# A change to a kernel

A Trainium2 kernel in raw Bass. Each change is traced through the code before it is run; then its result is given, and at the end why.

## The inputs

From the reference program:

~~~python
kernel_name = 'mk_conv_seq_d4_conv_nchw16_r4_045031'
~~~

The reference program's inputs, by name, type and shape:

~~~text
x: float32 [16, 16, 32, 32]
L0_conv_pn_g: float32 [1024]
L0_conv_pn_b: float32 [1024]
L0_conv_Wqk_p: float32 [1024, 2048]
L0_conv_Wv_p: float32 [1024, 1024]
L0_conv_conv_p_w: float32 [128, 1, 3, 3]
L0_conv_conv_p_b: float32 [128]
L0_conv_Wout_p: float32 [1024, 1024]
L0_conv_pln_g: float32 [1024]
L0_conv_pln_b: float32 [1024]
L0_conv_Wqk_w: float32 [1024, 2048]
L0_conv_wn_g: float32 [16384]
L0_conv_wn_b: float32 [16384]
L0_conv_Wv_w: float32 [16384, 1024]
L0_conv_conv_w_w: float32 [128, 1, 3, 3]
L0_conv_conv_w_b: float32 [128]
L0_conv_Wout_w: float32 [1024, 16384]
L1_conv_w1: float32 [16, 16, 3, 3]
L1_conv_b1: float32 [16]
L1_conv_w2: float32 [16, 16, 3, 3]
L1_conv_b2: float32 [16]
L2_conv_w1: float32 [16, 16, 3, 3]
L2_conv_b1: float32 [16]
L2_conv_w2: float32 [16, 16, 3, 3]
L2_conv_b2: float32 [16]
L3_conv_alpha_param: float32 []
L3_conv_beta_param: float32 []
~~~

## The kernel

This version passes the check below. Parts that the changes do not touch are left out, as marked.

~~~python
from contextlib import ExitStack
import concourse.bass as bass
from concourse import mybir
F32 = mybir.dt.float32
FR = mybir.dt.float32r
ALU = mybir.AluOpType
ACT = mybir.ActivationFunctionType
AX = mybir.AxisListType
P = 128
B, C, S = 16, 16, 32
HEADS = 8
PS = 8
PPW = S // PS
TOK = B * PPW * PPW
PD = PS * PS * C
WD = S * S * C
DH = PD // HEADS
KC = PD // P
TT = TOK // P
NBLK = TT * HEADS
BL = B // TT
G = 4
RG = S // G
WP = S + 2
ROWF = WP * B
ROW = S * B
NSLOT = 4
SLOTF = KC * 1024
PREFIX = ["q", "V0", "V1", "k", "V2", "V3", "V4", "v", "V5", "V6", "V7", "wq", "wk", "o"]
NV = WD // P // KC
NO = WD // 1024
V_FIRST = 8
STEPS = 10
NCH = 4
CC = C // NCH
HALF = ROW // 2
SLOTS = STEPS * NCH
LOOP_FROM = NCH + 3
LOOPS = (SLOTS + 1 - LOOP_FROM) // NCH
LOOP_END = LOOP_FROM + NCH * LOOPS
LN_EPS, D_EPS, DT = 1e-5, 1e-6, 0.01
LN2 = 0.6931471805599453
NCONV = 4
WB = 8
WAVES = S // WB
NPIECE = 4
QUAD = 32
def columns(w, layer):
    return (0 if w == 0 else WB * w - 1 - layer), (S if w == WAVES - 1 else WB * (w + 1) - 1 - layer)
def convs_after(s):
    if s == NO - 1:
        return [(WAVES - 1, layer) for layer in range(NCONV)]
    return [(w, s - G + 1 - G * w) for w in range(WAVES - 1) if 0 <= s - G + 1 - G * w < NCONV]
def halo_rows(eng, copy, shifts, w, layer, source, waits, halo_sem):
    a_, b_ = columns(w, layer)
    src, halo = source
    at = slice(a_ * B, b_ * B)
    cols = lambda part, g0, g1, dw: src[part, g0:g1, a_ + dw:b_ + dw, :].rearrange("p g w b -> p g (w b)")
    for semaphore, count in waits:
        eng.wait_ge(semaphore, count)
    for dw in shifts:
        copy(halo[dw * QUAD:(dw + 1) * QUAD, 1:G, at], cols(slice(P - QUAD, P), 0, G - 1, dw)).then_inc(halo_sem, 1)
    for n, dw in enumerate(shifts):
        eng.wait_ge(halo_sem, (w * NCONV + layer) * 2 * len(shifts) + n + 1)
        copy(halo[dw * QUAD:dw * QUAD + C, 0:G - 1, at], cols(slice(0, C), 1, G, dw)).then_inc(halo_sem, 1)
def pairs_done(w, layer, h):
    return (w * NCONV // 2 + layer // 2) * 2 + h + 1
PARAMS = [("pn_g", KC), ("pn_b", KC), ("pln_g", KC), ("pln_b", KC), ("wn_g", P), ("wn_b", P),
          ("cp_w", 9), ("cp_b", 1), ("cw_w", KC), ("cw_b", KC), ("conv_b", NCONV), ("alpha", 1), ("beta", 1),
          ("ident", P), ("mask", P), ("pool", P)]
COL, _at = {}, 0
for _n, _w in PARAMS:
    COL[_n] = (_at, _at + _w)
    _at += _w
NPARAM = _at
UX = ((1, "SV"), (-1, "-SV"))
UY = ((0, "2DV"), (1, "DV"), (-1, "DV"))
UXY = ((2, "DS"), (1, "2DS"), (-1, "-2DS"), (-2, "-DS"))
UYY = ((0, "6DD"), (1, "4DD"), (-1, "4DD"), (2, "DD"), (-2, "DD"))
UXX = ((0, "-2SS"), (2, "SS"), (-2, "SS"))
MATS = ["SV", "-SV", "DV", "2DV", "SS", "-2SS", "DS", "2DS", "-2DS", "-DS", "DD", "4DD", "6DD"]
NF = (S - 2) * B
EDGE_BANK = (3, 4, 0, 1)
NVM = 2 * len(MATS) * P
def build(nc, x_patch, x_window, x_conv, params, wqk_p, wv_p, wout_p, wqk_w, wv_w, wout_w,
          conv_band, conv_halo, vmats, edge, out):
    with ExitStack() as ctx:
        def sb(name, cols):
            return ctx.enter_context(nc.sbuf_tensor(name, [P, cols], F32))
        def sem(name):
            return ctx.enter_context(nc.semaphore(name))
        with ExitStack() as shared:
            vmr = shared.enter_context(nc.sbuf_tensor("vmr", [P, NVM], FR))
            u_parts = shared.enter_context(nc.sbuf_tensor("u_parts", [P, 2 * NCH * ROWF], FR))
        ring = sb("ring", NSLOT * SLOTF)
        prm = sb("prm", NPARAM)
# ... lines 97 to 100 left out
        reg_b = sb("reg_b", 2048)
# ... lines 102 to 107 left out
        bank = ctx.enter_context(nc.psum_tensor("bank", [P, 8, 512], F32))
        def par(name):
            a, b = COL[name]
            return prm[:, a:b]
# ... lines 112 to 128 left out
        at = [0]
        def sm(cols):
            at[0] += cols
            return small[:, at[0] - cols:at[0]]
        rstd_p, patch_part, patch_part2 = (reg_c[:, n * TOK:(n + 1) * TOK] for n in range(1, 4))
        wsum, wsq_sum, wrstd, pl_sum, pl_sq_sum, pl_rstd = (sm(B) for _ in range(6))
        pl = sm(KC * B)
        pl_sq = reg_f[:, 0:KC * B]
        pln = sm(KC * 2 * B)
        negmax, psum_exp, pinv = sm(NBLK), sm(NBLK), sm(NBLK)
        logit, lmax, wexp, wwt, omd, fct, line, ds, nds = (sm(2) for _ in range(9))
        eps_ln = sm(1)
        dst = sm(TOK // 4)
        wft = sm(KC * 2 * B)
        ld_patch, ld_prm, ld_win, ld_img = sem("ld_patch"), sem("ld_prm"), sem("ld_win"), sem("ld_img")
        ld_slot = [sem(f"ld_slot{r}") for r in range(NSLOT)]
        ld_band, ld_vm = sem("ld_band"), sem("ld_vm")
        pe = {n: sem("pe_" + n) for n in (
            "slot_used", "patch_mean", "patch_var", "win_mean", "pool", "win_var", "pl_mean", "pl_var", "qkv",
            "scores", "vt", "pt", "attn", "out", "ds", "conv", "fld1", "fld2", "edge", "chunk")}
        ve = {n: sem("ve_" + n) for n in (
            "order", "consts", "patch_part", "patch_centred", "fl", "win_sums", "win_centred", "win_sq_sums", "xw", "pl_sums",
            "pl_sq_sums", "pln", "negmax", "prob", "pf", "dsl", "stage", "conv", "bank_turn", "img",
            "clip1", "clip2", "num", "slope", "outer", "cross", "kh", "cliph", "diff", "clipd", "u", "pad", "fin", "halo", "u_in")}
        ac = {n: sem("ac_" + n) for n in (
            "order", "patch_sq", "patch_std", "fl", "win_sq", "win_std", "pl_std", "qkv", "vt", "exp", "pt", "rows",
            "wwk", "wv", "conv", "p2", "sqr", "lnw", "psq", "w15", "lnd", "inv", "beta", "x3", "hi", "halo", "u_in")}
        po = {n: sem("po_" + n) for n in ("zero", "stat", "bandz", "pick", "vm", "padz", "lo", "cxy", "m", "absum", "hn")}
        ld_last, st_out = [sem(f"ld_last{n}") for n in range(NPIECE)], sem("st_out")
        block = ctx.enter_context(nc.Block())
        stat = reg_e
        STATF = KC * B + B
        stat_v = [reg_e[:, 1024 + m * STATF:1024 + (m + 1) * STATF] for m in range(4)]
        CB = (RG + 2) * C
        bands = reg_c[:, 0:3 * NCONV * CB].rearrange("p (m n) -> p m n", n=CB)
        hmats = xw[:, 0:2 * NCONV * P].rearrange("p (m n) -> p m n", n=P)
        halo_of = {0: reg_e[:, :].rearrange("p (g n) -> p g n", g=G), 1: reg_f[:, :].rearrange("p (g n) -> p g n", g=G)}
        def halo_source(layer):
            return (xa4, halo_of[0]) if layer % 2 == 0 else (xb4, halo_of[1])
        def halo_waits(w, layer):
            if layer == 0:
                return [(ve["stage"], G * (w + 1)), (po["zero"], 4)]
            before = ve if layer % 2 == 0 else ac
            return [(before["conv"], pairs_done(w, layer - 1, 1))]
        la = [NVM + 2 * NCH * ROWF]
        def arena(cols):
            la[0] += cols
            return ring[:, la[0] - cols:la[0]]
        u = [reg_a[:, x * ROWF:(x + 1) * ROWF] for x in range(3)] + [reg_g[:, 0:ROWF]]
        u3 = lambda c: u[c].rearrange("p (w b) -> p w b", b=B)
        x3 = arena(NCH * ROW).rearrange("p (x n) -> p x n", x=NCH)
        edge_m = arena(P)
        dual = lambda cols: [arena(cols) for _ in range(2)]
        u_hi = [u_parts[:, c * ROWF:(c + 1) * ROWF] for c in range(NCH)]
        u_lo = [u_parts[:, (NCH + c) * ROWF:(NCH + c + 1) * ROWF] for c in range(NCH)]
        u_in = lambda c: u[c][:, B:(S + 1) * B]
        u_half = lambda c, half: u[c][:, B + half * HALF:B + (half + 1) * HALF]
        vm = ring[:, la[0]:la[0] + NVM]
        fld = dual(5 * NF)
        p2, cxy, mxy, slope = dual(NF), dual(NF), dual(NF), dual(NF)
        ab, abs_ = dual(2 * NF), dual(NF)
        num = dual(2 * NF)
        lnw, den = dual(NF), dual(2 * NF)
        kh = dual(2 * NF)
        hb, dif = ([reg_b[:, n * NF:(n + 1) * NF] for n in ns] for ns in ((0, 1), (2, 3)))
        assert la[0] <= NSLOT * SLOTF
        def bank_set(q):
            return 5 - 5 * q
        def fields_in(q, n, m=1):
            return bank[:, bank_set(q) + n:bank_set(q) + n + m, 0:NF]
        def mat(name, first):
            n = MATS.index(name) + (0 if first else len(MATS))
            return vmr[:, n * P:(n + 1) * P]
        def slot_ready(eng, k):
            eng.wait_ge(ld_slot[k % NSLOT], 16 * (k // NSLOT + 1))
        k0 = len(PREFIX)
        k1 = k0 + NV - V_FIRST
        U_PREFIX = V_FIRST + 2
        U_V = U_PREFIX + NV - V_FIRST
        U_ALL = U_V + NO
# ... lines 209 to 218 left out
        def _(sp):
            sp.dma_start(reg_a[:, :], x_patch).then_inc(ld_patch, 16)
            sp.dma_start(xw[:, 0:P * B], x_window).then_inc(ld_win, 16)
            vslot = 0
            for k, kind in enumerate(PREFIX + ["V"] * NSLOT):
                if k >= NSLOT:
                    sp.wait_ge(*released[k - NSLOT])
                if kind in ("q", "k"):
                    n0 = 0 if kind == "q" else PD
                    src = wqk_p.rearrange("(p k) n -> p k n", k=KC)[:, :, n0:n0 + PD]
                elif kind == "v":
                    src = wv_p.rearrange("(p k) n -> p k n", k=KC)
                elif kind == "o":
                    src = wout_p.rearrange("(h d) n -> d h n", d=DH)
                elif kind in ("wq", "wk"):
                    src = wqk_w[("wq", "wk").index(kind)].rearrange("p (k n) -> p k n", k=KC)
                else:
                    src = wv_w[vslot].rearrange("p (k n) -> p k n", k=KC)
                    vslot += 1
                sp.dma_start(slot[k % NSLOT], src).then_inc(ld_slot[k % NSLOT], 16)
            with sp.Fori(1, (NV - V_FIRST) // NSLOT) as i:
                for m in range(NSLOT):
                    sp.wait_ge(pe["slot_used"], i * NSLOT + (U_PREFIX + m - NSLOT + 1))
                    r = (k0 + m) % NSLOT
                    sp.dma_start(ring[:, r * SLOTF:(r + 1) * SLOTF], wv_w[i * NSLOT + (V_FIRST + m)]).then_inc(ld_slot[r], 16)
            with sp.Fori(0, NO // NSLOT - 1) as i:
                for m in range(NSLOT):
                    sp.wait_ge(pe["slot_used"], i * NSLOT + (U_V + m - NSLOT + 1))
                    r = (k1 + m) % NSLOT
                    sp.dma_start(ring[:, r * SLOTF:(r + 1) * SLOTF], wout_w[i * NSLOT + m]).then_inc(ld_slot[r], 16)
            for s_ in range(NO - NSLOT, NO):
                sp.wait_ge(pe["slot_used"], U_V + s_ - NSLOT + 1)
                r = (k1 + s_) % NSLOT
                if s_ < NO - 1:
                    sp.dma_start(ring[:, r * SLOTF:(r + 1) * SLOTF], wout_w[s_]).then_inc(ld_slot[r], 16)
            for n in range(NPIECE):
                sp.dma_start(ring[:, r * SLOTF + n * SLOTF // NPIECE:r * SLOTF + (n + 1) * SLOTF // NPIECE],
                             wout_w[NO - 1, :, n * SLOTF // NPIECE:(n + 1) * SLOTF // NPIECE]).then_inc(ld_last[n], 16)
            sp.wait_ge(pe["slot_used"], U_ALL)
            sp.dma_start(vm, vmats).then_inc(ld_vm, 16)
            sp.dma_start(edge_m, edge).then_inc(ld_vm, 16)
            for x in range(NCH):
                sp.wait_ge(ve["fin"], x + 1)
                sp.dma_start(out[x * P:(x + 1) * P, :], x3[:, x, :]).then_inc(st_out, 16)
            sp.wait_ge(st_out, 16 * NCH)
        @block.tensor
        def _(te):
            def used(ins):
                ins.then_inc(pe["slot_used"], 1)
            def all_sum(dst, src, ready, value, signal):
                te.wait_ge(ready, value)
                te.matmul(dst, ones[:, :], src, start=True, stop=True).then_inc(pe[signal], 1)
            def project_t(k, first, between=None):
                slot_ready(te, k)
# ... lines 273 to 286 left out
            def thin(k, lhs, b_, n0, start, stop, pieces=False):
                for c in range(KC):
                    if pieces and c % (KC // NPIECE) == 0:
                        te.wait_ge(ld_last[c // (KC // NPIECE)], 16)
                    for j in range(4):
                        ins = te.matmul(bank[32 * j:32 * j + 32, b_, n0:n0 + 256], lhs(c),
                                        slot[k % NSLOT][:, c, 256 * j:256 * j + 256],
                                        start=start and c == 0, stop=stop and c == KC - 1, skip_group_check=True)
                return ins
            def v_slot(s):
                k = PREFIX.index(f"V{s}")
                slot_ready(te, k)
                used(thin(k, lambda c: xw[:, (s * KC + c) * B:(s * KC + c) * B + 2 * B], 7, 0, s == 0, False))
# ... lines 300 to 306 left out
            def window_sums():
                te.wait_ge(ve["patch_centred"], 1)
                all_sum(bank[:, 0, 0:B], wsq_sum, ve["win_sq_sums"], 1, "win_var")
                all_sum(bank[:, 1, 0:B], pl_sum, ve["pl_sums"], 1, "pl_mean")
# ... lines 311 to 386 left out
            def conv(w, layer):
                a_, b_ = columns(w, layer)
                src, halo = halo_source(layer)
                out_ = lambda g: bank[:, g, 0:(b_ - a_) * B]
                for g in range(G):
                    if layer % 2:
                        te.wait_ge(ac["conv"], pairs_done(w, layer - 1, g // 2))
                    elif layer:
                        te.wait_ge(ve["conv"], pairs_done(w, layer - 1, g // 2))
                    elif w:
                        te.wait_ge(ve["conv"], pairs_done(w - 1, NCONV - 1, g // 2))
                    for dw in range(3):
                        te.matmul(out_(g), bands[:, layer * 3 + dw, C:C + P],
                                  src[:, g, a_ + dw:b_ + dw, :], start=(dw == 0), stop=False)
                te.wait_ge(ac["halo"], 2 * (w * NCONV + layer + 1))
                te.wait_ge(ve["halo"], 4 * (w * NCONV + layer + 1))
                for g in range(G):
                    te.matmul(out_(g), hmats[0:6 * C, layer + (NCONV if g == G - 1 else 0), :], halo[0:6 * C, g, a_ * B:b_ * B],
                              start=False, stop=True).then_inc(pe["conv"], 1)
            def chunk_rows(x, g, half):
                w0 = half * S // 2
                return te.matmul(bank[QUAD * g:QUAD * (g + 1), 4 + x, (1 - half) * HALF:(2 - half) * HALF],
                                 pick[:, x * QUAD:(x + 1) * QUAD],
                                 xa4[:, g, 1 + w0:1 + w0 + S // 2, :], start=True, stop=True, skip_group_check=True)
            for s_ in range(NO):
# ... lines 412 to 416 left out
                if s_ == NO - 1:
                    te.wait_ge(po["pick"], 1)
                    te.wait_ge(ve["conv"], pairs_done(WAVES - 2, NCONV - 1, 1))
                    for x in range(NCH):
                        te.wait_ge(ve["bank_turn"], NO + x + 1)
# ... lines 422 to 424 left out
                for w, layer in convs_after(s_):
# ... lines 426 to 429 left out
                    conv(w, layer)
            te.wait_ge(ac["u_in"], NCH)
            for h in range(2):
                te.wait_ge(ve["conv"], pairs_done(WAVES - 1, NCONV - 1, h))
                for x in range(NCH):
                    for g in (2 * h, 2 * h + 1):
                        ins = chunk_rows(x, g, 1)
                    if h:
                        ins.then_inc(pe["chunk"], 1)
            def stencil(dst, part, first, terms, high):
                p3 = part.rearrange("p (w b) -> p w b", b=B)
                for n, (off, m) in enumerate(terms):
                    last = te.matmul(dst[:, 0:NF], mat(m, first), p3[:, 2 + off:S + off, :],
                                     start=(high and n == 0), stop=(not high and n == len(terms) - 1))
                return last
            def fields(k, c, first, reuse):
                b1 = bank_set((c + 1) % 2)
                if first and c == 0:
                    te.wait_ge(ac["u_in"], NCH + 2)
                    te.wait_ge(ve["u_in"], 2)
                te.wait_ge(ac["hi"], k)
                if reuse:
                    te.wait_ge(ve["kh"], k - 2)
                for n, terms in enumerate((UX, UY, UXY)):
                    stencil(bank[:, b1 + n, :], u_hi[c], first, terms, True)
# ... lines 455 to 458 left out
                if reuse or c:
                    te.wait_ge(ve["clip2"], k - 1)
                for n, terms in enumerate((UYY, UXX)):
                    stencil(bank[:, 3 + n, :], u_hi[c], first, terms, True)
# ... lines 463 to 467 left out
                fields(c + 1, c, True, c >= 2)
            with te.Fori(1, STEPS) as i:
                for c in range(NCH):
                    fields(i * NCH + (c + 1), c, False, True)
            for x in range(NCH):
                if x < 2:
                    te.wait_ge(ve["clip2"], SLOTS)
                else:
                    te.wait_ge(ve["kh"], SLOTS - 1)
                te.wait_ge(ve["pad"], SLOTS - NCH + x + 1)
                te.matmul(bank[:, EDGE_BANK[x], :], edge_m, u_in(x), start=True, stop=True).then_inc(pe["edge"], 1)
        @block.vector
        def _(v):
            n_order = [0]
            def then(ins):
                n_order[0] += 1
                ins.then_inc(ve["order"], 1)
                v.wait_ge(ve["order"], n_order[0])
            def kb(row, k):
                return row.unsqueeze(1).to_broadcast([P, k, row.shape[1]])
# ... lines 488 to 498 left out
            then(v.tensor_scalar(mean, bank[:, 0, 0:TOK], 1.0 / PD, None, ALU.mult))
            v.tensor_tensor(fl, fl, kb(mean, KC), ALU.subtract).then_inc(ve["patch_centred"], 1)
            for w2 in range(2):
                ins = v.tensor_reduce(reg_g[:, w2 * 256:(w2 + 1) * 256],
# ... lines 503 to 518 left out
            v.wait_ge(pe["pool"], 1)
            v.tensor_tensor(xwk, xwk, kb(wsum, P), ALU.subtract).then_inc(ve["win_centred"], 1)
            for q in range(4):
                then(v.tensor_copy(pl[32 * q:32 * q + 32, :], bank[32 * q:32 * q + 32, 3, q * P:(q + 1) * P]))
# ... lines 523 to 536 left out
            then(v.tensor_tensor(xwk, xwk, par("wn_g").unsqueeze(2).to_broadcast([P, P, B]), ALU.mult))
            v.tensor_tensor(xwk, xwk, par("wn_b").unsqueeze(2).to_broadcast([P, P, B]), ALU.add).then_inc(ve["xw"], 1)
            v.wait_ge(ac["pl_std"], 1)
            then(v.reciprocal(pl_rstd, pl_rstd))
            then(v.tensor_tensor(pl3, pl3, kb(pl_rstd, KC), ALU.mult))
            then(v.tensor_tensor(pl3, pl3, par("pln_g").unsqueeze(2).to_broadcast([P, KC, B]), ALU.mult))
            v.tensor_tensor(pln.rearrange("p (k b) -> p k b", b=2 * B)[:, :, 0:B], pl3,
                            par("pln_b").unsqueeze(2).to_broadcast([P, KC, B]), ALU.add).then_inc(ve["pln"], 1)
            for n in range(4):
                v.wait_ge(pe["scores"], n + 1)
                if n == 0:
                    v.wait_ge(ac["qkv"], 12)
                then(v.scalar_tensor_tensor(prob[:, 4 * n:4 * n + 4, :],
                                            bank[:, n, :].rearrange("p (i k) -> p i k", k=P), DH ** -0.5,
                                            kb(par("mask"), 4), ALU.mult, ALU.add))
            v.tensor_reduce(negmax, prob, AX.X, ALU.max, negate=True).then_inc(ve["negmax"], 1)
            v.wait_ge(ac["vt"], 4)
            then(v.tensor_scalar(reg_g[:, :], reg_f[:, :], par("cp_w")[:, 4:5], par("cp_b"), ALU.mult, ALU.add))
# ... lines 555 to 588 left out
            v.wait_ge(pe["slot_used"], U_PREFIX)
            v.wait_ge(ac["wwk"], 1)
            qk = reg_b[:, 256:512]
            then(v.tensor_tensor(qk, bank[:, 6, 0:256], reg_b[:, 0:256], ALU.mult))
            then(v.tensor_reduce(logit, qk.rearrange("p (h d) -> p h d", h=2), AX.X, ALU.add))
            then(v.tensor_scalar(logit, logit, DH ** -0.5, None, ALU.mult))
            then(v.tensor_reduce(lmax, logit.unsqueeze(2), AX.X, ALU.max))
            v.tensor_tensor(logit, logit, lmax, ALU.subtract).then_inc(ve["dsl"], 1)
            v.wait_ge(ac["wwk"], 2)
            then(v.tensor_reduce(lmax, wexp.unsqueeze(2), AX.X, ALU.add))
            then(v.reciprocal(lmax, lmax))
# ... lines 600 to 609 left out
            then(v.tensor_scalar(reg_b[:, 0:64], ones[:, 0:64], ds[:, 0:1], None, ALU.mult))
            v.tensor_scalar(reg_b[:, 64:128], ones[:, 0:64], ds[:, 1:2], None, ALU.mult).then_inc(ve["dsl"], 1)
            v.wait_ge(pe["ds"], 1)
            for t in range(TT):
# ... lines 614 to 618 left out
            for t in range(TT):
# ... lines 620 to 623 left out
                v.tensor_tensor(xv, xv, tr.rearrange("p w (g b) -> p w g b", b=BL), ALU.add).then_inc(ve["img"], 1)
            v.wait_ge(ac["wv"], 1)
            wv_s, w0, t1, t2 = (reg_b[:, 256 * n:256 * n + 256] for n in range(4))
            for h in range(2):
# ... lines 628 to 635 left out
            v.tensor_tensor(wft, t1, t2, ALU.add).then_inc(ve["bank_turn"], NSLOT)
            def conv(w, layer):
                a_, b_ = columns(w, layer)
                for h in range(2):
                    v.wait_ge(pe["conv"], (w * NCONV + layer) * G + 2 * h + 2)
                    xv = xa4[:, 2 * h:2 * h + 2, 1 + a_:1 + b_, :]
                    v.scalar_tensor_tensor(
                        xv, bank[:, 2 * h:2 * h + 2, 0:(b_ - a_) * B].rearrange("p g (w b) -> p g w b", b=B),
                        par("conv_b")[:, layer:layer + 1], xv, ALU.add, ALU.add).then_inc(ve["conv"], 1)
            for s_ in range(NO):
                i, m = s_ // NSLOT, s_ % NSLOT
# ... lines 647 to 650 left out
                xv = xa4[:, m, 1 + WB * i:1 + WB * (i + 1), :]
                v.tensor_tensor(xv, xv, tr.rearrange("p (w b) -> p w b", b=2 * B)[:, :, 0:B],
                                ALU.add).then_inc(ve["stage"], 1)
                for w, layer in convs_after(s_):
                    halo_rows(v, v.tensor_copy, (1, 2), w, layer, halo_source(layer), halo_waits(w, layer), ve["halo"])
                    if layer % 2:
                        conv(w, layer)
            def f(par_, n, m=1):
                return fld[par_][:, n * NF:(n + m) * NF]
            def slot_step(k, q, c, new, old, end, first=False):
                n = 1 - q
                if old:
                    v.wait_ge(po["m"], k - 1)
                    v.tensor_tensor(num[n][:, 0:NF], mxy[n], fields_in(n, 2)[:, 0, :], ALU.subtract).then_inc(ve["num"], 1)
                if new:
                    v.wait_ge(pe["fld1"], k)
                    v.tensor_scalar(f(q, 0, 3).rearrange("p (x n) -> p x n", x=3), fields_in(q, 0, 3), 10.0, -10.0,
                                    ALU.min, ALU.max).then_inc(ve["clip1"], 1)
                if old:
                    v.wait_ge(ve["num"], k - 1)
                    v.wait_ge(po["hn"], k - 1)
                    v.wait_ge(ac["inv"], k - 1)
                    v.tensor_tensor(kh[n].rearrange("p (x n) -> p x n", x=2), num[n].rearrange("p (x n) -> p x n", x=2),
                                    fields_in(n, 0, 2), ALU.mult).then_inc(ve["kh"], 1)
                if new:
                    v.wait_ge(pe["fld2"], k)
                    v.tensor_scalar(f(q, 3, 2).rearrange("p (x n) -> p x n", x=2), bank[:, 3:5, 0:NF], 10.0, -10.0,
                                    ALU.min, ALU.max).then_inc(ve["clip2"], 1)
                    v.wait_ge(ac["sqr"], k)
                    v.scalar_tensor_tensor(slope[q], fields_in(q, 1)[:, 0, :], 1.0, p2[q],
                                           ALU.add, ALU.add).then_inc(ve["slope"], 1)
                    v.wait_ge(ve["clip2"], k)
                    v.scalar_tensor_tensor(ab[q].rearrange("p (x n) -> p x n", x=2), fields_in(q, 0, 2), 1.0,
                                           f(q, 3, 2).rearrange("p (x n) -> p x n", x=2),
                                           ALU.add, ALU.mult).then_inc(ve["outer"], 1)
                if end:
                    v.wait_ge(ac["beta"], k - 2)
                    v.scalar_tensor_tensor(dif[q], kh[q][:, 0:NF], par("alpha"), hb[q],
                                           ALU.mult, ALU.add).then_inc(ve["diff"], 1)
                if old:
                    v.wait_ge(ve["kh"], k - 1)
                    v.tensor_scalar(kh[n], kh[n], 5.0, -5.0, ALU.min, ALU.max).then_inc(ve["cliph"], 1)
                if end:
                    v.wait_ge(ve["diff"], k - 2)
                    v.tensor_scalar(dif[q], dif[q], 1.0, -1.0, ALU.min, ALU.max).then_inc(ve["clipd"], 1)
                if new:
                    v.wait_ge(po["cxy"], k)
                    v.scalar_tensor_tensor(cxy[q], cxy[q], -2.0, f(q, 2), ALU.mult, ALU.mult).then_inc(ve["cross"], 1)
                if end:
                    v.wait_ge(ve["clipd"], k - 2)
                    if first:
                        v.wait_ge(ac["x3"], k - 2)
                    inner = u[c][:, 2 * B:S * B]
                    v.scalar_tensor_tensor(inner, dif[q], DT, inner,
                                           ALU.mult, ALU.add).then_inc(ve["u"], 1)
                    v.wait_ge(ve["u"], k - 2)
                    v.tensor_copy(u3(c)[:, 1:S + 1:S - 1, :], u3(c)[:, 2:S:S - 3, :]).then_inc(ve["pad"], 1)
            for n in ("alpha", "beta"):
                then(v.scalar_tensor_tensor(par(n), par(n), -1.0, par(n), ALU.mult, ALU.max))
            for x in range(1, NCH, 2):
                v.wait_ge(pe["chunk"], NCH + x + 1)
                v.tensor_copy(u_half(x, 1), bank[:, 4 + x, 0:HALF]).then_inc(ve["u_in"], 1)
            finished = ((0,), (1,), (2, 3))
            for k in range(1, LOOP_FROM):
                slot_step(k, k % 2, (k - 3) % NCH, True, k > 1, k > 2, True)
            with v.Fori(1, LOOPS + 1) as i:
                for m in range(NCH):
                    slot_step(i * NCH + (m + 3), (m + 3) % 2, m, True, True, True)
            for k in range(LOOP_END, SLOTS + 3):
                slot_step(k, k % 2, (k - 3) % NCH, k <= SLOTS, k <= SLOTS + 1, True, False)
                for x in finished[k - SLOTS] if k >= SLOTS else ():
                    v.wait_ge(pe["edge"], x + 1)
                    v.wait_ge(ac["x3"], x + 1)
                    v.scalar_tensor_tensor(x3[:, x, :], bank[:, EDGE_BANK[x], :], 0.7, x3[:, x, :],
                                           ALU.mult, ALU.add).then_inc(ve["fin"], 1)
        @block.scalar
        def _(a):
            a.dma_start(prm[:, :], params).then_inc(ld_prm, 16)
            nc.scalar.preload_act_table_set("sqrt_and_others")
            a.wait_ge(ve["consts"], 1)
            a.wait_ge(ve["patch_centred"], 1)
            a.activation(reg_b[:, :], reg_a[:, :], ACT.Square).then_inc(ac["patch_sq"], 1)
            a.wait_ge(pe["patch_var"], 1)
            a.activation(rstd_p, bank[:, 1, 0:TOK], ACT.Sqrt, bias=eps_ln, scale=1.0 / PD).then_inc(ac["patch_std"], 1)
            a.wait_ge(ld_prm, 16)
            for c in range(KC):
                a.wait_ge(ve["fl"], c + 1)
                a.activation(fl[:, c, :], fl[:, c, :], ACT.Identity, bias=par("pn_b")[:, c:c + 1]).then_inc(ac["fl"], 1)
            a.wait_ge(ve["win_centred"], 1)
            a.activation(reg_g[:, :], xw[:, 0:P * B], ACT.Square).then_inc(ac["win_sq"], 1)
            for n in range(4):
                if n == 2:
                    a.wait_ge(pe["win_var"], 1)
                    a.activation(wrstd, bank[:, 0, 0:B], ACT.Sqrt, bias=eps_ln, scale=1.0 / WD).then_inc(ac["win_std"], 1)
                a.wait_ge(pe["qkv"], n + 1)
                a.activation(reg_c[:, n * 512:(n + 1) * 512], bank[:, 4 + n % 2, :], ACT.Copy).then_inc(ac["qkv"], 1)
            a.wait_ge(po["zero"], 1)
            a.dma_start(xa4[:, :, 1:S + 1, :], x_conv.rearrange("p (g w b) -> p g w b", g=G, b=B)).then_inc(ld_img, 16)
            for n in range(4):
                a.wait_ge(pe["qkv"], 4 + n + 1)
                a.activation(reg_d[:, n * 512:(n + 1) * 512], bank[:, 4 + n % 2, :], ACT.Copy).then_inc(ac["qkv"], 1)
            a.wait_ge(pe["pl_var"], 1)
            a.activation(pl_rstd, bank[:, 2, 0:B], ACT.Sqrt, bias=eps_ln, scale=1.0 / PD).then_inc(ac["pl_std"], 1)
            for n in range(4):
                a.wait_ge(pe["qkv"], 8 + n + 1)
                a.activation(reg_e[:, n * 512:(n + 1) * 512], bank[:, 4 + n % 2, :], ACT.Copy).then_inc(ac["qkv"], 1)
            for n in range(4):
                a.wait_ge(pe["vt"], n + 1)
                a.activation(reg_f[:, n * 512:(n + 1) * 512], bank[:, 4 + n % 2, :], ACT.Copy).then_inc(ac["vt"], 1)
            a.wait_ge(ve["negmax"], 1)
            for i in range(NBLK):
                a.activation(prob[:, i, :], prob[:, i, :], ACT.Exp, bias=negmax[:, i:i + 1],
                             accum_out=psum_exp[:, i:i + 1]).then_inc(ac["exp"], 1)
            for n in range(4):
                a.wait_ge(pe["pt"], n + 1)
                a.activation(reg_b[:, n * 512:(n + 1) * 512], bank[:, 4 + n % 2, :], ACT.Copy).then_inc(ac["pt"], 1)
            a.wait_ge(pe["slot_used"], U_PREFIX)
            a.activation(reg_b[:, 0:256], bank[:, 6, 256:512], ACT.Copy).then_inc(ac["wwk"], 1)
            a.wait_ge(ve["dsl"], 1)
            a.activation(wexp, logit, ACT.Exp).then_inc(ac["wwk"], 1)
            for n in range(4):
                a.wait_ge(pe["out"], n + 1)
                a.activation(reg_c[:, n * 512:(n + 1) * 512], bank[:, 4 + n % 2, :], ACT.Copy).then_inc(ac["rows"], 1)
            a.wait_ge(pe["slot_used"], U_V)
            a.wait_ge(ve["img"], TT)
            a.activation(reg_b[:, 0:256], bank[:, 7, 0:256], ACT.Copy).then_inc(ac["wv"], 1)
            nc.scalar.preload_act_table_set("natural_log_exp_and_others")
            for w, layer in [c for s_ in range(NO) for c in convs_after(s_)]:
                a_, b_ = columns(w, layer)
                halo_rows(a, lambda o, i: a.activation(o, i, ACT.Copy), (0,), w, layer, halo_source(layer),
                          halo_waits(w, layer), ac["halo"])
                if (w, layer) == (WAVES - 1, 0):
                    a.wait_ge(po["padz"], 2)
                    for x in range(NCH):
                        a.wait_ge(pe["chunk"], x + 1)
                        a.activation(u_half(x, 0), bank[:, 4 + x, HALF:2 * HALF], ACT.Copy).then_inc(ac["u_in"], 1)
                if layer % 2:
                    continue
                for h in range(2):
                    a.wait_ge(pe["conv"], (w * NCONV + layer) * G + 2 * h + 2)
                    a.activation(xb4[:, 2 * h:2 * h + 2, 1 + a_:1 + b_, :],
                                 bank[:, 2 * h:2 * h + 2, 0:(b_ - a_) * B].rearrange("p g (w b) -> p g w b", b=B),
                                 ACT.Relu, bias=par("conv_b")[:, layer:layer + 1]).then_inc(ac["conv"], 1)
            def u_there(c):
                a.wait_ge(ac["u_in"], NCH + c // 2 + 1)
                if c % 2:
                    a.wait_ge(ve["u_in"], c // 2 + 1)
            def high(k, c, later):
                if not later:
                    u_there(c)
                    a.activation(u_hi[c], u[c], ACT.Copy).then_inc(ac["hi"], 1)
                    return
                a.wait_ge(ve["pad"], k - NCH)
                a.wait_ge(pe["fld2"], k - NCH)
                a.activation(u_hi[c][:, B:(S + 1) * B], u_in(c), ACT.Copy).then_inc(ac["hi"], 1)
            def slot_step(k, q, new, end, c, first=False):
                if c is not None:
                    high(k + 1, c, not first or k >= NCH)
                if end:
                    a.wait_ge(ve["cliph"], k - 2)
                    a.activation(hb[q], kh[q][:, NF:2 * NF], ACT.Copy, scale=par("beta")).then_inc(ac["beta"], 1)
                if not new:
                    return
                a.wait_ge(ve["clip1"], k)
                a.activation(p2[q], fld[q][:, 0:NF], ACT.Square).then_inc(ac["p2"], 1)
                a.activation(fields_in(q, 0, 3), fld[q][:, 0:3 * NF].rearrange("p (x n) -> p x n", x=3),
                             ACT.Square).then_inc(ac["sqr"], 1)
                a.wait_ge(ve["slope"], k)
                a.activation(lnw[q], slope[q], ACT.Ln, bias=D_EPS).then_inc(ac["lnw"], 1)
                a.activation(den[q][:, 0:NF], slope[q], ACT.Square).then_inc(ac["psq"], 1)
                a.wait_ge(ac["lnw"], k)
                a.activation(den[q][:, NF:2 * NF], lnw[q], ACT.Exp, bias=LN2, scale=1.5).then_inc(ac["w15"], 1)
                a.wait_ge(ac["psq"], k)
                a.wait_ge(ac["w15"], k)
                a.activation(den[q], den[q], ACT.Ln, bias=D_EPS).then_inc(ac["lnd"], 1)
                a.wait_ge(ve["outer"], k)
                a.wait_ge(ac["lnd"], k)
                a.activation(fields_in(q, 0, 2), den[q].rearrange("p (x n) -> p x n", x=2), ACT.Exp,
                             scale=-1.0).then_inc(ac["inv"], 1)
                if first and k <= NCH:
                    a.activation(x3[:, k - 1, :], u_in(k - 1), ACT.Copy, scale=0.3).then_inc(ac["x3"], 1)
            for x in (0, 2):
                a.wait_ge(pe["chunk"], NCH + x + 1)
                a.activation(u_half(x, 1), bank[:, 4 + x, 0:HALF], ACT.Copy).then_inc(ac["u_in"], 1)
            high(1, 0, False)
            for k in range(1, LOOP_FROM):
                slot_step(k, k % 2, True, k > 2, k % NCH, True)
            with a.Fori(1, LOOPS + 1) as i:
                for m in range(NCH):
                    slot_step(i * NCH + (m + 3), (m + 3) % 2, True, True, (m + 3) % NCH)
            for k in range(LOOP_END, SLOTS + 3):
                slot_step(k, k % 2, k <= SLOTS, True, k % NCH if k < SLOTS else None)
        @block.gpsimd
        def _(p):
            p.memset(xa[:, :], 0.0).then_inc(po["zero"], 1)
            p.wait_ge(pe["scores"], 4)
            p.memset(reg_d[:, :], 0.0).then_inc(po["zero"], 1)
            p.wait_ge(pe["attn"], 4)
            p.wait_ge(ve["xw"], 1)
            for m in range(NSLOT):
                n = V_FIRST + m
                p.tensor_copy(stat_v[m], xw[:, n * KC * B:n * KC * B + STATF]).then_inc(po["stat"], 1)
# ... lines 853 to 877 left out
            p.memset(reg_a[:, :], 0.0).then_inc(po["padz"], 1)
            p.memset(reg_g[:, :], 0.0).then_inc(po["padz"], 1)
            p.wait_ge(ld_vm, 32)
            p.tensor_copy(vmr[:, :], vm).then_inc(po["vm"], 1)
            def low(k, c, later=True):
                p.wait_ge(ac["hi"], k)
                at = slice(B, (S + 1) * B) if later else slice(0, ROWF)
                p.tensor_tensor(u_lo[c][:, at], u[c][:, at], u_hi[c][:, at].bitcast(F32),
                                ALU.subtract).then_inc(po["lo"], 1)
            def slot_step(k, q, c, new, old, padded, later=True):
                n = 1 - q
                if old:
                    if padded:
                        p.wait_ge(ve["pad"], k - 3)
                    p.wait_ge(ve["cross"], k - 1)
                    p.tensor_tensor(abs_[n], ab[n][:, 0:NF], ab[n][:, NF:2 * NF], ALU.add).then_inc(po["absum"], 1)
                    p.wait_ge(po["absum"], k - 1)
                    p.tensor_tensor(num[n][:, NF:2 * NF], abs_[n], cxy[n], ALU.add).then_inc(po["hn"], 1)
                if c is not None:
                    low(k + 1, c, later)
                if new:
                    p.wait_ge(ve["clip1"], k)
                    p.tensor_tensor(cxy[q], fld[q][:, 0:NF], fld[q][:, NF:2 * NF], ALU.mult).then_inc(po["cxy"], 1)
                    p.wait_ge(ve["clip2"], k)
                    p.tensor_tensor(mxy[q], fld[q][:, 3 * NF:4 * NF], fld[q][:, 4 * NF:5 * NF], ALU.mult).then_inc(po["m"], 1)
            low(1, 0, False)
            for k in range(1, LOOP_FROM):
                slot_step(k, k % 2, k % NCH, True, k > 1, k > 3, k >= NCH)
            with p.Fori(1, LOOPS + 1) as i:
                for m in range(NCH):
                    slot_step(i * NCH + (m + 3), (m + 3) % 2, (m + 3) % NCH, True, True, True)
            for k in range(LOOP_END, SLOTS + 2):
                slot_step(k, k % 2, k % NCH if k < SLOTS else None, k <= SLOTS, True, True)
    return nc
def vertical_operators(np):
    sv = np.eye(S) * 2 + np.eye(S, k=1) + np.eye(S, k=-1)
    dv = np.eye(S, k=1) - np.eye(S, k=-1)
    edge = np.eye(S)
    edge[0], edge[S - 1] = edge[1], edge[S - 2]
    ops = {"SV": sv / 8, "DV": dv / 8, "SS": sv @ sv / 64, "DS": dv @ sv / 64, "DD": dv @ dv / 64}
    def op(name):
        factor = name[:-2]
        return {"": 1, "-": -1}.get(factor) or int(factor), ops[name[-2:]]
    four = lambda m: np.kron(m.T, np.eye(CC))
    mats = [four(op(n)[0] * op(n)[1]) for n in MATS] + [four(op(n)[0] * op(n)[1] @ edge) for n in MATS]
    return (np.concatenate(mats, 1).astype(np.float32), four(edge).astype(np.float32))
def kernel(**inputs):
# ... lines 925 to 948 left out
    cols = {
# ... lines 950 to 955 left out
        "conv_b": np.tile(conv_b.T, (RG, 1)),
# ... lines 957 to 966 left out
    for n in ("x_patch", "x_window", "x_conv", "params", "wqk_p", "wv_p", "wout_p", "wqk_w", "wv_w", "wout_w",
# ... lines 968 to 970 left out
        args.append(nc.dram_tensor(n, arrays[n].shape, F32, kind="ExternalInput").ap())
    args.append(nc.dram_tensor("out", (NCH * P, ROW), F32, kind="ExternalOutput").ap())
# ... lines 973 to 977 left out
~~~

## The check

Each version is built for the chip and then run in the instruction-level simulator with its race detector on. The run must end, and the outputs must be finite and agree with the reference within bounds. A version can fail by a data race, a semaphore race, a deadlock, NaN or inf, wrong values, a read of memory that it has not written, or a refusal by the build. The simulator fills memory that was never written with NaN and refuses most reads of bytes that still belong to an earlier tile.

## Change 1, to the kernel above

~~~diff
--- before.py
+++ after.py
@@ -139,6 +139,7 @@
         logit, lmax, wexp, wwt, omd, fct, line, ds, nds = (sm(2) for _ in range(9))
         eps_ln = sm(1)
         dst = sm(TOK // 4)
+        neg_ab, ten_ab, mid_ab = sm(2), sm(2), sm(1)
         wft = sm(KC * 2 * B)
         ld_patch, ld_prm, ld_win, ld_img = sem("ld_patch"), sem("ld_prm"), sem("ld_win"), sem("ld_img")
         ld_slot = [sem(f"ld_slot{r}") for r in range(NSLOT)]
@@ -149,10 +150,10 @@
         ve = {n: sem("ve_" + n) for n in (
             "order", "consts", "patch_part", "patch_centred", "fl", "win_sums", "win_centred", "win_sq_sums", "xw", "pl_sums",
             "pl_sq_sums", "pln", "negmax", "prob", "pf", "dsl", "stage", "conv", "bank_turn", "img",
-            "clip1", "clip2", "num", "slope", "outer", "cross", "kh", "cliph", "diff", "clipd", "u", "pad", "fin", "halo", "u_in")}
+            "clip1", "clipxy", "clip2", "num", "slope", "outer", "cross", "kh", "diff", "clipd", "u", "scales", "fin", "halo", "u_in")}
         ac = {n: sem("ac_" + n) for n in (
             "order", "patch_sq", "patch_std", "fl", "win_sq", "win_std", "pl_std", "qkv", "vt", "exp", "pt", "rows",
-            "wwk", "wv", "conv", "p2", "sqr", "lnw", "psq", "w15", "lnd", "inv", "beta", "x3", "hi", "halo", "u_in")}
+            "wwk", "wv", "conv", "p2", "sqr", "sqxy", "lnw", "psq", "w15", "lnd", "inv", "low_end", "ends", "x3", "pad", "hi", "halo", "u_in")}
         po = {n: sem("po_" + n) for n in ("zero", "stat", "bandz", "pick", "vm", "padz", "lo", "cxy", "m", "absum", "hn")}
         ld_last, st_out = [sem(f"ld_last{n}") for n in range(NPIECE)], sem("st_out")
         block = ctx.enter_context(nc.Block())
@@ -190,7 +191,8 @@
         num = dual(2 * NF)
         lnw, den = dual(NF), dual(2 * NF)
         kh = dual(2 * NF)
-        hb, dif = ([reg_b[:, n * NF:(n + 1) * NF] for n in ns] for ns in ((0, 1), (2, 3)))
+        up, ends = dual(2 * NF), dual(2 * NF)
+        dif = reg_b[:, 0:NF]
         assert la[0] <= NSLOT * SLOTF
         def bank_set(q):
             return 5 - 5 * q
@@ -474,7 +476,7 @@
                     te.wait_ge(ve["clip2"], SLOTS)
                 else:
                     te.wait_ge(ve["kh"], SLOTS - 1)
-                te.wait_ge(ve["pad"], SLOTS - NCH + x + 1)
+                te.wait_ge(ac["pad"], SLOTS - NCH + x + 1)
                 te.matmul(bank[:, EDGE_BANK[x], :], edge_m, u_in(x), start=True, stop=True).then_inc(pe["edge"], 1)
         @block.vector
         def _(v):
@@ -657,15 +659,14 @@
                         conv(w, layer)
             def f(par_, n, m=1):
                 return fld[par_][:, n * NF:(n + m) * NF]
-            def slot_step(k, q, c, new, old, end, first=False):
+            def slot_step(k, q, c, new, old, first=False):
                 n = 1 - q
-                if old:
-                    v.wait_ge(po["m"], k - 1)
-                    v.tensor_tensor(num[n][:, 0:NF], mxy[n], fields_in(n, 2)[:, 0, :], ALU.subtract).then_inc(ve["num"], 1)
                 if new:
                     v.wait_ge(pe["fld1"], k)
-                    v.tensor_scalar(f(q, 0, 3).rearrange("p (x n) -> p x n", x=3), fields_in(q, 0, 3), 10.0, -10.0,
+                    v.tensor_scalar(f(q, 0, 2).rearrange("p (x n) -> p x n", x=2), fields_in(q, 0, 2), 10.0, -10.0,
                                     ALU.min, ALU.max).then_inc(ve["clip1"], 1)
+                    v.tensor_scalar(fields_in(q, 2)[:, 0, :], fields_in(q, 2)[:, 0, :], 10.0, -10.0,
+                                    ALU.min, ALU.max).then_inc(ve["clipxy"], 1)
                 if old:
                     v.wait_ge(ve["num"], k - 1)
                     v.wait_ge(po["hn"], k - 1)
@@ -683,41 +684,45 @@
                     v.scalar_tensor_tensor(ab[q].rearrange("p (x n) -> p x n", x=2), fields_in(q, 0, 2), 1.0,
                                            f(q, 3, 2).rearrange("p (x n) -> p x n", x=2),
                                            ALU.add, ALU.mult).then_inc(ve["outer"], 1)
-                if end:
-                    v.wait_ge(ac["beta"], k - 2)
-                    v.scalar_tensor_tensor(dif[q], kh[q][:, 0:NF], par("alpha"), hb[q],
-                                           ALU.mult, ALU.add).then_inc(ve["diff"], 1)
+                    v.wait_ge(po["cxy"], k)
+                    v.wait_ge(ve["clipxy"], k)
+                    v.scalar_tensor_tensor(cxy[q], cxy[q], -2.0, fields_in(q, 2)[:, 0, :],
+                                           ALU.mult, ALU.mult).then_inc(ve["cross"], 1)
                 if old:
-                    v.wait_ge(ve["kh"], k - 1)
-                    v.tensor_scalar(kh[n], kh[n], 5.0, -5.0, ALU.min, ALU.max).then_inc(ve["cliph"], 1)
-                if end:
-                    v.wait_ge(ve["diff"], k - 2)
-                    v.tensor_scalar(dif[q], dif[q], 1.0, -1.0, ALU.min, ALU.max).then_inc(ve["clipd"], 1)
+                    v.wait_ge(ac["ends"], k - 1)
+                    v.scalar_tensor_tensor(dif, ends[n][:, 0:NF], mid_ab, ends[n][:, NF:2 * NF],
+                                           ALU.subtract, ALU.add).then_inc(ve["diff"], 1)
+                    v.wait_ge(ve["diff"], k - 1)
+                    v.tensor_scalar(dif, dif, 1.0, -1.0, ALU.min, ALU.max).then_inc(ve["clipd"], 1)
+                    v.wait_ge(ve["clipd"], k - 1)
+                    if first and k - 1 <= NCH:
+                        v.wait_ge(ac["x3"], k - 1)
+                    inner = u[c][:, 2 * B:S * B]
+                    v.scalar_tensor_tensor(inner, dif, -DT, inner,
+                                           ALU.mult, ALU.add).then_inc(ve["u"], 1)
                 if new:
-                    v.wait_ge(po["cxy"], k)
-                    v.scalar_tensor_tensor(cxy[q], cxy[q], -2.0, f(q, 2), ALU.mult, ALU.mult).then_inc(ve["cross"], 1)
-                if end:
-                    v.wait_ge(ve["clipd"], k - 2)
-                    if first:
-                        v.wait_ge(ac["x3"], k - 2)
-                    inner = u[c][:, 2 * B:S * B]
-                    v.scalar_tensor_tensor(inner, dif[q], DT, inner,
-                                           ALU.mult, ALU.add).then_inc(ve["u"], 1)
-                    v.wait_ge(ve["u"], k - 2)
-                    v.tensor_copy(u3(c)[:, 1:S + 1:S - 1, :], u3(c)[:, 2:S:S - 3, :]).then_inc(ve["pad"], 1)
+                    v.wait_ge(po["m"], k)
+                    v.wait_ge(ac["sqxy"], k)
+                    v.tensor_tensor(num[q][:, 0:NF], mxy[q], fields_in(q, 2)[:, 0, :], ALU.subtract).then_inc(ve["num"], 1)
             for n in ("alpha", "beta"):
                 then(v.scalar_tensor_tensor(par(n), par(n), -1.0, par(n), ALU.mult, ALU.max))
+            both = prm[:, COL["alpha"][0]:COL["beta"][1]]
+            then(v.tensor_scalar(neg_ab, both, -1.0, None, ALU.mult))
+            then(v.tensor_scalar(ten_ab, both, 10.0, None, ALU.mult))
+            then(v.tensor_tensor(mid_ab, par("alpha"), par("beta"), ALU.add))
+            v.tensor_scalar(mid_ab, mid_ab, 5.0, None, ALU.mult).then_inc(ve["scales"], 1)
             for x in range(1, NCH, 2):
                 v.wait_ge(pe["chunk"], NCH + x + 1)
                 v.tensor_copy(u_half(x, 1), bank[:, 4 + x, 0:HALF]).then_inc(ve["u_in"], 1)
-            finished = ((0,), (1,), (2, 3))
+            v.wait_ge(ve["scales"], 1)
+            finished = ((0, 1), (2, 3))
             for k in range(1, LOOP_FROM):
-                slot_step(k, k % 2, (k - 3) % NCH, True, k > 1, k > 2, True)
+                slot_step(k, k % 2, (k - 2) % NCH, True, k > 1, True)
             with v.Fori(1, LOOPS + 1) as i:
                 for m in range(NCH):
-                    slot_step(i * NCH + (m + 3), (m + 3) % 2, m, True, True, True)
-            for k in range(LOOP_END, SLOTS + 3):
-                slot_step(k, k % 2, (k - 3) % NCH, k <= SLOTS, k <= SLOTS + 1, True, False)
+                    slot_step(i * NCH + (m + 3), (m + 3) % 2, (m + 1) % NCH, True, True)
+            for k in range(LOOP_END, SLOTS + 2):
+                slot_step(k, k % 2, (k - 2) % NCH, k <= SLOTS, True)
                 for x in finished[k - SLOTS] if k >= SLOTS else ():
                     v.wait_ge(pe["edge"], x + 1)
                     v.wait_ge(ac["x3"], x + 1)
@@ -795,29 +800,41 @@
                 a.wait_ge(ac["u_in"], NCH + c // 2 + 1)
                 if c % 2:
                     a.wait_ge(ve["u_in"], c // 2 + 1)
+            def pad(k, c):
+                a.wait_ge(ve["u"], k)
+                a.activation(u3(c)[:, 1:S + 1:S - 1, :], u3(c)[:, 2:S:S - 3, :], ACT.Copy).then_inc(ac["pad"], 1)
             def high(k, c, later):
                 if not later:
                     u_there(c)
                     a.activation(u_hi[c], u[c], ACT.Copy).then_inc(ac["hi"], 1)
                     return
-                a.wait_ge(ve["pad"], k - NCH)
+                pad(k - NCH, c)
+                a.wait_ge(ac["pad"], k - NCH)
                 a.wait_ge(pe["fld2"], k - NCH)
                 a.activation(u_hi[c][:, B:(S + 1) * B], u_in(c), ACT.Copy).then_inc(ac["hi"], 1)
-            def slot_step(k, q, new, end, c, first=False):
+            def slot_step(k, q, new, old, c, first=False):
+                n = 1 - q
                 if c is not None:
                     high(k + 1, c, not first or k >= NCH)
-                if end:
-                    a.wait_ge(ve["cliph"], k - 2)
-                    a.activation(hb[q], kh[q][:, NF:2 * NF], ACT.Copy, scale=par("beta")).then_inc(ac["beta"], 1)
+                if new:
+                    a.wait_ge(ve["clip1"], k)
+                    a.activation(p2[q], fld[q][:, 0:NF], ACT.Square).then_inc(ac["p2"], 1)
+                    a.activation(fields_in(q, 0, 2), fld[q][:, 0:2 * NF].rearrange("p (x n) -> p x n", x=2),
+                                 ACT.Square).then_inc(ac["sqr"], 1)
+                if old:
+                    a.wait_ge(ve["kh"], k - 1)
+                    a.activation(up[n], kh[n], ACT.Relu, bias=5.0).then_inc(ac["low_end"], 1)
+                    a.wait_ge(ac["low_end"], k - 1)
+                    a.activation(ends[n][:, 0:NF], up[n][:, 0:NF], ACT.Relu, bias=ten_ab[:, 0:1], scale=neg_ab[:, 0:1])
+                    a.activation(ends[n][:, NF:2 * NF], up[n][:, NF:2 * NF], ACT.Relu, bias=ten_ab[:, 1:2],
+                                 scale=neg_ab[:, 1:2]).then_inc(ac["ends"], 1)
                 if not new:
                     return
-                a.wait_ge(ve["clip1"], k)
-                a.activation(p2[q], fld[q][:, 0:NF], ACT.Square).then_inc(ac["p2"], 1)
-                a.activation(fields_in(q, 0, 3), fld[q][:, 0:3 * NF].rearrange("p (x n) -> p x n", x=3),
-                             ACT.Square).then_inc(ac["sqr"], 1)
                 a.wait_ge(ve["slope"], k)
                 a.activation(lnw[q], slope[q], ACT.Ln, bias=D_EPS).then_inc(ac["lnw"], 1)
                 a.activation(den[q][:, 0:NF], slope[q], ACT.Square).then_inc(ac["psq"], 1)
+                a.wait_ge(ve["cross"], k)
+                a.activation(fields_in(q, 2)[:, 0, :], fields_in(q, 2)[:, 0, :], ACT.Square).then_inc(ac["sqxy"], 1)
                 a.wait_ge(ac["lnw"], k)
                 a.activation(den[q][:, NF:2 * NF], lnw[q], ACT.Exp, bias=LN2, scale=1.5).then_inc(ac["w15"], 1)
                 a.wait_ge(ac["psq"], k)
@@ -833,13 +850,18 @@
                 a.wait_ge(pe["chunk"], NCH + x + 1)
                 a.activation(u_half(x, 1), bank[:, 4 + x, 0:HALF], ACT.Copy).then_inc(ac["u_in"], 1)
             high(1, 0, False)
+            a.wait_ge(ve["scales"], 1)
             for k in range(1, LOOP_FROM):
-                slot_step(k, k % 2, True, k > 2, k % NCH, True)
+                slot_step(k, k % 2, True, k > 1, k % NCH, True)
             with a.Fori(1, LOOPS + 1) as i:
                 for m in range(NCH):
                     slot_step(i * NCH + (m + 3), (m + 3) % 2, True, True, (m + 3) % NCH)
-            for k in range(LOOP_END, SLOTS + 3):
+            for k in range(LOOP_END, SLOTS + 2):
                 slot_step(k, k % 2, k <= SLOTS, True, k % NCH if k < SLOTS else None)
+                if k > SLOTS - 2:
+                    pad(k - 1, (k - 2) % NCH)
+                if k == SLOTS - 2:
+                    pad(SLOTS - 3, 0)
         @block.gpsimd
         def _(p):
             p.memset(xa[:, :], 0.0).then_inc(po["zero"], 1)
@@ -884,11 +906,11 @@
                 at = slice(B, (S + 1) * B) if later else slice(0, ROWF)
                 p.tensor_tensor(u_lo[c][:, at], u[c][:, at], u_hi[c][:, at].bitcast(F32),
                                 ALU.subtract).then_inc(po["lo"], 1)
-            def slot_step(k, q, c, new, old, padded, later=True):
+            def slot_step(k, q, c, new, old, after, later=True):
                 n = 1 - q
                 if old:
-                    if padded:
-                        p.wait_ge(ve["pad"], k - 3)
+                    if after:
+                        p.wait_ge(ve["u"], k - 2)
                     p.wait_ge(ve["cross"], k - 1)
                     p.tensor_tensor(abs_[n], ab[n][:, 0:NF], ab[n][:, NF:2 * NF], ALU.add).then_inc(po["absum"], 1)
                     p.wait_ge(po["absum"], k - 1)
@@ -902,7 +924,7 @@
                     p.tensor_tensor(mxy[q], fld[q][:, 3 * NF:4 * NF], fld[q][:, 4 * NF:5 * NF], ALU.mult).then_inc(po["m"], 1)
             low(1, 0, False)
             for k in range(1, LOOP_FROM):
-                slot_step(k, k % 2, k % NCH, True, k > 1, k > 3, k >= NCH)
+                slot_step(k, k % 2, k % NCH, True, k > 1, k > 2, k >= NCH)
             with p.Fori(1, LOOPS + 1) as i:
                 for m in range(NCH):
                     slot_step(i * NCH + (m + 3), (m + 3) % 2, (m + 3) % NCH, True, True, True)
~~~

### Trace

1. Hunks in diff order.
 - `small` gains `neg_ab`, `ten_ab`, `mid_ab` (5 columns), ahead of `wft`.
 - Semaphores: `ve` gains `clipxy`, `scales` and loses `cliph`, `pad`; `ac` gains `sqxy`, `low_end`, `ends`, `pad` and loses `beta`.
 - The arena gains `up`, `ends`; `hb` goes, and `dif` becomes one buffer in `reg_b`.
 - The edge matmul waits on `ac["pad"]`.
 - Vector: the xy field is clipped in PSUM, the update runs one slot after the fields, and `num` moves to the end of its slot. The scales are computed and the loop bounds change.
 - Scalar: `pad` is written here, the clip of `kh` becomes a Relu chain, `sqxy` is added and the tail has extra pads.
 - GpSimd: the pad wait becomes `ve["u"] >= k - 2`.

2. Space. `KC` = 8, so `ring` has 4 * 8192 = 32768 columns. `NVM` = 3328 and the u parts are 8 * 544 = 4352, giving 7680. Adding `x3` 2048 and `edge_m` 128 gives 9856. With `NF` = 480: `fld` 4800 gives 14656, four duals 3840 give 18496, `ab` 1920 and `abs_` 960 give 21376, `num` 1920 gives 23296, `lnw` and `den` 2880 give 26176, `kh` 1920 gives 28096, `up` and `ends` 3840 give 31936. That is under 32768, so the assert holds. The width of `small` is in a left-out line; the growth is 20 bytes.

3. Algebra. `up` = relu(kh + 5). Each end is relu(10a - a*up) = a*(5 - clip(kh)), since a is made non-negative. `dif` = endA - 5(a+b) + endB = -(a*clip + b*clip). The factor `-DT` restores the sign, and the symmetric clip to 1 is unaffected. `alpha` and `beta` are adjacent in `PARAMS`, so `both` is two columns. `ve["scales"]` is waited for by Vector and Scalar before their slots, and earlier scale operations use `then`. The arithmetic is right.

4. Can the xy PSUM bank collide? Slot k uses bank `bank_set(q) + 2`. Vector clips it after `fld1`; `cross` waits for `clipxy`; Scalar's `sqxy` waits for `cross` k; `num` waits for `sqxy` k. TensorE's refill waits for `kh` k-2, and `kh` follows `num` k-2. Scalar's `sqr` now touches banks 0 and 1 of the set only, after `clip1`, while `clipxy` works in the third bank. Every pair is ordered, and the PSUM writes are fp32.

5. Are the reused buffers ordered?
 - `mxy[q]` is rewritten by GpSimd at slot k after `ve["u"] >= k - 2`; that `u` is issued in Vector slot k-1, after `num` k-2.
 - `kh[n]` is rewritten after Vector has waited for `ends` k-3.
 - `ends[n]` is rewritten after `kh` k-1, which comes behind `diff` k-3 on Vector.
 - `fld[q]` is rewritten after the waits for `sqr`, `cxy` and `m` of k-2.
 - The first Relu into `ends` carries no increment, but the second follows it on Scalar, a strict FIFO queue by the Trainium skill's PSUM page, and carries it.
 - `inner` of channel c is written after `cxy` k, which sits behind GpSimd's `low` on its queue; the early slots also wait for `x3`.

6. Does a middle slot cycle? Take k = 10. Scalar does `high(11, 2)`, which needs `u` 7, done in Vector slot 8. It then needs `clip1` 10, then `kh` 9; Vector's `kh` 9 needs `num` 9, `hn` 9 and `inv` 9, all from slot 9 work or GpSimd's slot 10 `old` part, which needs `u` 8 and `cross` 9. Vector then needs `sqr` 10, given before Scalar waits for `kh`. Vector's `diff` 9 needs `ends` 9, which Scalar gives before waiting for `slope` 10. Vector's `num` 10 needs `sqxy` 10, which needs `cross` 10, already issued. The steady state moves on.

7. Count the pads. `SLOTS` = 40, `LOOP_FROM` = 7, `LOOPS` = (41 - 7) // 4 = 8, `LOOP_END` = 39. On Scalar `high(k + 1, ...)` is later from k = 4: k = 4 gives `pad(1, 0)`, k = 5 and 6 give pads 2 and 3. The dynamic loop covers k = 7 to 38 and gives pads 4 to 35. The tail at k = 39 gives `high(40, 3)`, so `pad(36, 3)`. That is 36 increments of `ac["pad"]`. At k = 40 and 41 the channel is `None`.

8. Which extra pads does the tail issue? The range is `range(LOOP_END, SLOTS + 2)`, so k = 39, 40, 41. `if k > SLOTS - 2` is k > 38: k = 39 gives `pad(38, 1)`, k = 40 gives `pad(39, 2)`, k = 41 gives `pad(40, 3)`. `if k == SLOTS - 2` asks for k = 38, yet 38 is the loop's last slot (i = 8, m = 3), whose body only calls `slot_step`. So `pad(SLOTS - 3, 0)` is never emitted. The total is 39 increments.

9. Can anything else raise `ac["pad"]`? It is a new name, incremented only inside the new Scalar `pad` helper. Its printed calls are the ones counted, and Scalar's tail is printed whole.

10. Follow TensorE. It waits for `SLOTS - NCH + x + 1`, which is 37, 38, 39, 40. The value reaches 37 after Scalar's k = 39, 38 after k = 40 and 39 after k = 41. So x = 0, 1, 2 pass, and x = 3 waits for 40 for ever. Vector at k = 41 handles `finished[1]` = (2, 3): it passes `pe["edge"] >= 3` and blocks at 4. Sync blocks on `ve["fin"] >= 4`, then could not reach `st_out` 64. No engine remains that can supply the count.

11. Does something fail sooner? The edge matmul for x = 0 passes on `pad(38, 1)`, so it reads channel 0 without its last column copy. Those bytes are finite and its pad was last written in an earlier step; `pad(38, 1)` itself waited for `ve["u"] >= 38`, so the read is ordered after the write of `u` 37. Channel 0's edge columns would be wrong, but outputs are compared only if the run ends. Edge banks 3 and 4 follow `clip2` 40, and banks 0 and 1 follow `kh` 39, so no bank clash comes first.

12. Is the build a risk? `bias=5.0` is a new constant beside the existing `D_EPS` and `LN2`; nothing is concluded from it.

13. Ranking. The missing 40th increment is certain on every schedule and stops TensorE, Vector and Sync at the last channel. The stale edge columns of channel 0 are real but stay masked by the stop. The forecast is a run that never ends, with TensorE held at `ac["pad"] >= 40` while the semaphore stays at 39.

Verdict before the run: it deadlocks (chance of passing: 2 in 100).

### Result

The version deadlocked.

~~~text
DeadlockException: Deadlock detected!
simulate(): machine quiescent with 9 timeline(s) still parked — deadlock:
  The program has branches, so an instruction said to be still to come may never run.
  Core 0: PE is stuck at I-2253 (Matmult, kernel.py:480): ac_pad (Sem191) is 39 and must be >= 40. Everything found on this core that adds to it has run; ACT I-3573 (Activation, kernel.py:805) is the last in program order.
  Core 0: DVE is stuck at I-3018 (EventSemaphore, just before kernel.py:729): pe_edge (Sem128) is 3 and must be >= 4. PE I-2253 (Matmult, kernel.py:480) would add 1, but PE is stuck at it.
  Core 0: ACT is stuck at I-3791 (EventSemaphore, just after kernel.py:805): barrier_Pool_Activation_PE_DVE_SP_release (Sem97) is 0 and must be >= 1. PL I-3800 (EventSemaphore) would add 4, but comes 1 instruction after I-3799, where PL is stuck.
  Core 0: SP is stuck at I-169 (DMACopy, kernel.py:264): ve_fin (Sem162) is 3 and must be >= 4. DVE I-3019 (TensorScalarPtr, kernel.py:729) would add 1, but comes 1 instruction after I-3018, where DVE is stuck.
  Core 0: PL is stuck at I-3799 (EventSemaphore, just after kernel.py:917): barrier_Pool_Activation_PE_DVE_SP_gather (Sem96) is 1 and must be >= 4. SP I-3796 (Drain, just after kernel.py:264) would add 1, but comes 2 instructions after I-169, where SP is stuck; 2 more instructions would add to it.
~~~

## Trying a fix

Steps 8 and 10 found it: PE stuck at `ac_pad` 39 of 40 is the unemitted `pad(SLOTS - 3, 0)`, and DVE at `pe_edge` 3 and SP at `ve_fin` 3 follow. The repair emits it at `LOOP_END`, before `pad(38, 1)`, so that count 37 means channel 0.

~~~diff
--- before.py
+++ after.py
@@ -859,8 +859,8 @@
             for k in range(LOOP_END, SLOTS + 2):
                 slot_step(k, k % 2, k <= SLOTS, True, k % NCH if k < SLOTS else None)
+                if k == LOOP_END:
+                    pad(SLOTS - 3, 0)
                 if k > SLOTS - 2:
                     pad(k - 1, (k - 2) % NCH)
-                if k == SLOTS - 2:
-                    pad(SLOTS - 3, 0)
         @block.gpsimd
         def _(p):
~~~

Scalar's k = 39 now gives pads 36, 37 and 38 in channel order 3, 0, 1, and k = 40 and 41 give 39 and 40, so all four edge matmuls pass with their own channel padded. `pad(37, 0)` needs `ve["u"]` 37, from Vector slot 38, which needs `ends` 37, already given; no new cycle arises. The remaining risk is wrong values, since the deadlock kept the outputs from being compared, but the recounted algebra agrees. Chance of passing: 90 in 100.

The patched version passed the check.

The run confirms that the 40th increment arrives and that the outputs agree with the reference; the patched version was not run on a chip. The patch cures the fault: it adds the missing copy rather than lowering a count, and keeps each pad in channel order. It gives up nothing of the change. The printed code shows no other place to mend, since Scalar's tail is the only one that issues pads outside `high`.

## Why change 1 failed

The rule is that a wait for a total needs every increment of that total to be emitted, and here each increment is also one channel's column copy. The missing increment comes from the unrolled tail: a Python `if` on `k` emits nothing when its value belongs to the `Fori` before it.

Before the change Vector's `slot_step` issued the pad copy straight after `u` under the same `end`, so an update could not lack its pad.

A chip would be harmed too. No instruction supplies the count, and the Trainium skill's page on debugging hangs names an unsatisfiable semaphore wait as a cause of hangs.

The trace in hindsight. The forecast was right. Step 8 decided it, with the counts of step 7 before it and the chain of waits in step 10.

Step 11's second fault, channel 0's final edge columns left uncopied while its matmul passes on `pad(38, 1)`, follows from the code but was hidden by the stop. The patched version does not have it, since `pad(37, 0)` is now the 37th increment.

Step 12 left the constant `bias=5.0` open and step 2 the width of `small`, the latter on a left-out line. The failing version already built and ran to the last channel, and the patched version passed, which settles both for this check.

To carry over. When work moves between a loop body and its unrolled tail, list the k values the tail really takes and test each `if k == ...` against them. Then total the increments by number and by channel against the last waits.
